# First version of a fused pre-norm graph layer (layer norm, attention and graph convolution over a dense adjacency, sigmoid gates, residual) in Bass with hand-written semaphores on five engines

A Trainium2 kernel in raw Bass, reviewed for correctness before it was run.

## The reference

~~~python
import numpy as np
import jax
import jax.numpy as jnp
def _softmax(x, axis=-1):
    return jax.nn.softmax(x, axis=axis)
def _gelu(x):
    return jax.nn.gelu(x, approximate=True)
def _silu(x):
    return jax.nn.silu(x)
def _sigmoid(x):
    return jax.nn.sigmoid(x)
def _layernorm(x, axis=-1, eps=1e-05):
    m = jnp.mean(x, axis=axis, keepdims=True)
    v = jnp.var(x, axis=axis, keepdims=True)
    return (x - m) / jnp.sqrt(v + eps)
def _scatter_add(tgt, idx, src, axis=0):
    return tgt.at[idx].add(src)
def _segment_sum(src, seg, n):
    return jax.ops.segment_sum(src, seg, n)
kernel_name = 'mk_adj_preln_d1_adj_r2_ff9b28'
def setup_inputs(seed: int=0):
    np.random.seed(seed)
    _w = jnp.asarray
    def _rec_inputs():
        import jax
        import jax.numpy as jnp
        _gk = jax.random.key(seed)
        x = -0.0005963 + 1.001 * jax.random.normal(jax.random.fold_in(_gk, 1), (2048, 256), jnp.float32)
        _w = (1.0 + jnp.arange(2048, dtype=jnp.float32)) ** (-0.5)
        _w = _w / _w.mean()
        _pij = jnp.clip(0.0078125 * _w[:, None] * _w[None, :], 0.0, 1.0)
        _a = jax.random.uniform(jax.random.fold_in(_gk, 2), (2048, 2048)) < _pij
        _af = _a.astype(jnp.float32)
        adj = _af
        return (x, adj)
    x, adj = _rec_inputs()
    def _L0_gnn_setup():
        import jax, jax.numpy as jnp
        import numpy as np
        N = 3072
        D_IN = 256
        D_OUT = 256
        DENSITY = 0.005
        key = jax.random.key(seed)
        ks = jax.random.split(key, 12)
        x = jax.random.normal(ks[0], (N, D_IN), dtype=jnp.float32)
        adj_a = (jax.random.uniform(ks[1], (N, N)) < DENSITY).astype(jnp.float32)
        adj_b = (jax.random.uniform(ks[2], (N, N)) < DENSITY).astype(jnp.float32)
        W_sa = jax.random.normal(ks[3], (D_IN, D_OUT), dtype=jnp.float32) * (1.414 / np.sqrt(D_IN + D_OUT))
        a_sa = jax.random.normal(ks[4], (1, 2 * D_OUT), dtype=jnp.float32) * (1.414 / np.sqrt(1 + 2 * D_OUT))
        stdv = 1.0 / np.sqrt(D_OUT)
        W_gcnb = jax.random.uniform(ks[5], (D_IN, D_OUT), minval=-stdv, maxval=stdv, dtype=jnp.float32)
        b_gcnb = jax.random.uniform(ks[6], (D_OUT,), minval=-stdv, maxval=stdv, dtype=jnp.float32)
        s = 1.0 / np.sqrt(2 * D_IN)
        Wa = jax.random.uniform(ks[7], (1, 2 * D_IN), minval=-s, maxval=s, dtype=jnp.float32)
        ba = jax.random.uniform(ks[8], (1,), minval=-s, maxval=s, dtype=jnp.float32)
        Wb = jax.random.uniform(ks[9], (1, 2 * D_IN), minval=-s, maxval=s, dtype=jnp.float32)
        bb = jax.random.uniform(ks[10], (1,), minval=-s, maxval=s, dtype=jnp.float32)
        return {'x': x, 'adj_a': adj_a, 'adj_b': adj_b, 'W_sa': W_sa, 'a_sa': a_sa, 'W_gcnb': W_gcnb, 'b_gcnb': b_gcnb, 'Wa': Wa, 'ba': ba, 'Wb': Wb, 'bb': bb}
    _L0_gnn_all = _L0_gnn_setup()
    _L0_gnn_in = {k: v for k, v in _L0_gnn_all.items() if k in ('W_sa', 'a_sa', 'W_gcnb', 'b_gcnb', 'Wa', 'ba', 'Wb', 'bb')}
    del _L0_gnn_all
    return {'x': x, 'adj': adj, 'L0_gnn_W_sa': _L0_gnn_in['W_sa'], 'L0_gnn_a_sa': _L0_gnn_in['a_sa'], 'L0_gnn_W_gcnb': _L0_gnn_in['W_gcnb'], 'L0_gnn_b_gcnb': _L0_gnn_in['b_gcnb'], 'L0_gnn_Wa': _L0_gnn_in['Wa'], 'L0_gnn_ba': _L0_gnn_in['ba'], 'L0_gnn_Wb': _L0_gnn_in['Wb'], 'L0_gnn_bb': _L0_gnn_in['bb']}
def reference(x, adj, L0_gnn_W_sa, L0_gnn_a_sa, L0_gnn_W_gcnb, L0_gnn_b_gcnb, L0_gnn_Wa, L0_gnn_ba, L0_gnn_Wb, L0_gnn_bb):
    import jax
    import jax.numpy as jnp
    def _L0_gnn_ref(x, adj_a, adj_b, W_sa, a_sa, W_gcnb, b_gcnb, Wa, ba, Wb, bb):
        import jax, jax.numpy as jnp
        import numpy as np
        N = 3072
        D_IN = 256
        D_OUT = 256
        DENSITY = 0.005
        type_sum_a = adj_a @ x
        type_sum_b = adj_b @ x
        attn_a = jax.nn.sigmoid(jnp.concatenate([type_sum_a, x], axis=1) @ Wa.T + ba)
        attn_b = jax.nn.sigmoid(jnp.concatenate([type_sum_b, x], axis=1) @ Wb.T + bb)
        h = x @ W_sa
        Hd = h.shape[1]
        s_left = h @ a_sa[0, :Hd]
        s_right = h @ a_sa[0, Hd:]
        scores = s_left[:, None] + s_right[None, :]
        e = jnp.where(adj_a != 0, jnp.exp(-jax.nn.leaky_relu(scores, 0.01)), 0.0)
        attn = e / (jnp.sum(e, axis=1, keepdims=True) + 1e-05)
        x_a = attn @ h
        x_b = adj_b @ (x @ W_gcnb) + b_gcnb
        return jax.nn.sigmoid(attn_a * x_a + attn_b * x_b)
    h = jnp.maximum(_layernorm(x, axis=-1), 0.0)
    x = x + _L0_gnn_ref(h, adj, adj, L0_gnn_W_sa, L0_gnn_a_sa, L0_gnn_W_gcnb, L0_gnn_b_gcnb, L0_gnn_Wa, L0_gnn_ba, L0_gnn_Wb, L0_gnn_bb)
    return x
_drawn_inputs = setup_inputs
def setup_inputs(seed=0):
    import zlib
    import numpy as np
    out = dict(_drawn_inputs(seed))
    spreads = {}
    factors = {'L0_gnn_W_sa': 2.942, 'L0_gnn_a_sa': 8.0, 'L0_gnn_b_gcnb': 23.426, 'L0_gnn_Wa': 4.262}
    for name, (base, spread) in spreads.items():
        noise = np.random.default_rng([zlib.crc32(name.encode()), seed]).standard_normal(out[name].shape)
        drawn = base * np.exp(spread * noise) if base else spread * noise
        out[name] = jnp.asarray(drawn.astype(out[name].dtype))
    for name, factor in factors.items():
        out[name] = (out[name] * factor).astype(out[name].dtype)
    return out
~~~

## The kernel

A first version; none has passed the check yet.

The kernel computes the whole layer in one launch. It normalises x, transposes it on the PE, forms all projections as fp16 high and low pairs, then streams the adjacency in chunks of 256 target nodes. The attention weight is factored so that the per-row factor exp(-0.01·s_left) cancels in the normalisation, which leaves one exponential per element and a `min` against a per-source value. ACT, DVE and PE work on different chunks through a ring of four buffers and two sets of four PSUM banks, and the sigmoids are evaluated as tanh.

~~~python
from contextlib import ExitStack
import math
import concourse.bass as bass
from concourse import mybir
F32 = mybir.dt.float32
F16 = mybir.dt.float16
I32 = mybir.dt.int32
ALU = mybir.AluOpType
ACT = mybir.ActivationFunctionType
P = 128
N = 2048
D = 256
NT = N // P
KT = D // P
GT = 4
NG = NT // GT
CW = 256
NCH = N // CW
TPC = CW // P
NP = NT // 2
RING = 4
BANK = 512
LO = 2.0 ** 11
H0_SCALE = 2.0 ** 6
W_SCALE = LO / H0_SCALE
E_SCALE = 2.0 ** 6
LOG_E = math.log(E_SCALE * LO)
LN_EPS = 1e-5
RSQRT_STEPS = 12
SUM_EPS = 1e-5
SL, SR, UA, UB, CA, CB = range(6)
NX = 6
C_AVEC, C_GATE, C_BAB, C_BIAS = 0, 4, 12, 14
C_END = C_BIAS + D
def build(nc, x, adj_t, weights, consts, out):
    with ExitStack() as ctx:
        def sb(name, shape, dt):
            return ctx.enter_context(nc.sbuf_tensor(name, shape, dt))
        def sem(name):
            return ctx.enter_context(nc.semaphore(name))
        ps = ctx.enter_context(nc.psum_tensor("ps", [P, 8, BANK], F32))
        w_sb = sb("w_sb", [P, KT, 3, D], F32)
        c_sb = sb("c_sb", [P, C_END], F32)
        w_hi = sb("w_hi", [P, KT, 2, D], F16)
        w_lo = sb("w_lo", [P, KT, 2, D], F16)
        wx = sb("wx", [P, KT, NX], F32)
        wx_hi = sb("wx_hi", [P, KT, NX], F16)
        wx_lo = sb("wx_lo", [P, KT, NX], F16)
        wrep_hi = sb("wrep_hi", [P, KT, P], F16)
        wrep_lo = sb("wrep_lo", [P, KT, P], F16)
        ident = sb("ident", [P, P], F32)
        x_sb = sb("x_sb", [P, NT, D], F32)
        stats = sb("stats", [P, NT, 6], F32)
        mean_var = sb("mean_var", [P, NT, 2], F32)
        rstd = sb("rstd", [P, NG, GT], F32)
        rs_v = sb("rs_v", [P, NG, GT], F32)
        rs_a = sb("rs_a", [P, NG, GT], F32)
        xn = sb("xn", [P, 2, GT, D], F32)
        h0t_hi = sb("h0t_hi", [P, KT, N], F16)
        h0t_lo = sb("h0t_lo", [P, KT, N], F16)
        mv_hi = sb("mv_hi", [P, NT, 2, D + 2], F16)
        mv_lo = sb("mv_lo", [P, NT, 2, D + 2], F16)
        exs = sb("exs", [P, NT, NX], F32)
        exp_arg = sb("exp_arg", [P, NT, 2], F32)
        exp_val = sb("exp_val", [P, NT, 2], F32)
        neg_sr = sb("neg_sr", [P, NT], F32)
        gate_c = sb("gate_c", [P, NT, 2], F32)
        sl_row = sb("sl_row", [P, N], F32)
        adj16 = sb("adj16", [P, 2, NT, CW], F16)
        e_raw = sb("e_raw", [P, RING, 2, CW], F32)
        e_msk = sb("e_msk", [P, RING, 2, CW], F32)
        e_hi = sb("e_hi", [P, 2, NT, CW], F16)
        e_lo = sb("e_lo", [P, 2, NT, CW], F16)
        low_a = sb("low_a", [P, 2, D + 2], F32)
        low_b = sb("low_b", [P, 2, D + 2], F32)
        sum_a = sb("sum_a", [P, 2, D + 2], F32)
        sum_b = sb("sum_b", [P, 2, D + 2], F32)
        small = sb("small", [P, 2, 8], F32)
        part_a = sb("part_a", [P, 2, D], F32)
        part_b = sb("part_b", [P, 2, D], F32)
        logit = sb("logit", [P, 2, D], F32)
        tanh_v = sb("tanh_v", [P, 2, D], F32)
        res = sb("res", [P, 2, D], F32)
        w_landed = sem("w_landed")
        c_landed = sem("c_landed")
        x_landed = [sem(f"x_landed{g}") for g in range(NG)]
        adj_landed = [[sem(f"adj_landed{s}{h}") for h in range(2)] for s in range(2)]
        ident_ready = sem("ident_ready")
        wl_product = sem("wl_product")
        wx_scaled = sem("wx_scaled")
        wx_high = sem("wx_high")
        wx_ready = sem("wx_ready")
        w_high = sem("w_high")
        w_ready = sem("w_ready")
        ones_ready = sem("ones_ready")
        stats_done = sem("stats_done")
        moments_done = sem("moments_done")
        rstd_done = sem("rstd_done")
        normed = sem("normed")
        xh_ready = sem("xh_ready")
        turned = sem("turned")
        h0t_high = sem("h0t_high")
        h0t_ready = sem("h0t_ready")
        sl_product = sem("sl_product")
        sl_ready = sem("sl_ready")
        narrow_product = sem("narrow_product")
        narrow_copied = sem("narrow_copied")
        narrow_high = sem("narrow_high")
        narrow_ready = sem("narrow_ready")
        exp_args = sem("exp_args")
        exp_vals = sem("exp_vals")
        eps_ready = sem("eps_ready")
        wide_product = sem("wide_product")
        wide_high = sem("wide_high")
        wide_ready = sem("wide_ready")
        exp_done = sem("exp_done")
        masked = sem("masked")
        e_high = sem("e_high")
        e_ready = sem("e_ready")
        banks_free = sem("banks_free")
        tile_done = sem("tile_done")
        low_copied = sem("low_copied")
        summed = sem("summed")
        gate_arg = sem("gate_arg")
        den_done = sem("den_done")
        rden_done = sem("rden_done")
        gate_tanh = sem("gate_tanh")
        gates_done = sem("gates_done")
        scaled = sem("scaled")
        logits_done = sem("logits_done")
        tanh_done = sem("tanh_done")
        res_ready = sem("res_ready")
        stored = [sem(f"stored{q}") for q in range(TPC)]
        adj_v = adj_t.rearrange("(j p) i -> p j i", p=P)
        x_v = x.rearrange("(t p) d -> p t d", p=P)
        def t_bank(g, k):
            return ps[:, 2 * (g % 2) + k, :]
        def wide_bank(t):
            return ps[:, 4 + t % 2, :].rearrange("p (m d) -> p m d", m=2)
        sl_bank = ps[:, 6, :]
        narrow_bank = ps[:, 7, 0:8 * GT].rearrange("p (t n) -> p t n", n=8)
        wl_bank = ps[:, 7, 0:2 * KT].rearrange("p (k n) -> p k n", k=KT)
        def out_bank(q, b):
            return ps[:, 4 * q + b, :]
        block = ctx.enter_context(nc.Block())
        @block.sync
        def _(sp):
            sp.dma_start(c_sb[:, :], consts).then_inc(c_landed, 16)
            for g in range(NG):
                sp.dma_start(x_sb[:, g * GT:(g + 1) * GT, :], x_v[:, g * GT:(g + 1) * GT, :]).then_inc(x_landed[g], 16)
            with sp.Fori(0, NCH) as c:
                for q in range(TPC):
                    sp.wait_ge(res_ready, c * TPC + q + 1)
                    sp.dma_start(out[bass.ds((c * TPC + q) * P, P), :], res[:, q, :]).then_inc(stored[q], 16)
            for q in range(TPC):
                sp.wait_ge(stored[q], 16 * NCH)
        @block.gpsimd
        def _(pool):
            def load_adj(slot, c):
                for half in range(2):
                    js = slice(half * NT // 2, (half + 1) * NT // 2)
                    pool.dma_start(adj16[:, slot, js, :], adj_v[:, js, bass.ds(c * CW, CW)])\
                        .then_inc(adj_landed[slot][half], 16)
            pool.memset(ident[:, :], 0.0).then_inc(ident_ready, 1)
            load_adj(0, 0)
            pool.wait_ge(ident_ready, 1)
            pool.affine_select(out=ident[:, :], in_=ident[:, :], compare_op=ALU.not_equal, fill=1.0,
                               base=0, pattern=[[-1, P]], channel_multiplier=1).then_inc(ident_ready, 1)
            load_adj(1, 1)
            for g in range(NG):
                pool.wait_ge(normed, (g + 1) * GT)
                xs = x_sb[:, g * GT:(g + 1) * GT, :]
                pool.tensor_scalar(xs, xs, 0.5, None, ALU.add).then_inc(xh_ready, 1)
            with pool.Fori(0, NCH // 2 - 1) as r:
                for slot in range(2):
                    pool.wait_ge(tile_done, r * 2 * TPC + (slot + 1) * TPC)
                    load_adj(slot, r * 2 + slot + 2)
        def exp_pair(act, c_slot, c, p, n):
            if n is not None:
                act.wait_ge(masked, n - RING + 1)
            for u in range(2):
                j = 2 * p + u
                ins = act.activation(e_raw[:, p % RING, u, :], sl_row[:, bass.ds(c * CW, CW)], ACT.Exp,
                                     bias=neg_sr[:, j:j + 1], scale=-0.99 / LO)
            ins.then_inc(exp_done, 1)
        def high_pair(act, c_slot, p, n):
            act.wait_ge(masked, n + 1)
            act.activation(e_hi[:, c_slot, 2 * p:2 * p + 2, :], e_msk[:, p % RING, :, :], ACT.Copy,
                           scale=1.0 / LO).then_inc(e_high, 1)
        def mask_pair(dve, c_slot, p, n, wait_ring):
            dve.wait_ge(exp_done, n + 1)
            if wait_ring:
                dve.wait_ge(e_high, n - RING + 1)
            for u in range(2):
                j = 2 * p + u
                ins = dve.scalar_tensor_tensor(out=e_msk[:, p % RING, u, :], in0=e_raw[:, p % RING, u, :],
                                               scalar=exp_val[:, j, 0:1], in1=adj16[:, c_slot, j, :],
                                               op0=ALU.min, op1=ALU.mult)
            ins.then_inc(masked, 1)
        def low_pair(dve, c_slot, p, n):
            dve.wait_ge(e_high, n + 1)
            dve.scalar_tensor_tensor(out=e_lo[:, c_slot, 2 * p:2 * p + 2, :], in0=e_hi[:, c_slot, 2 * p:2 * p + 2, :],
                                     scalar=-LO, in1=e_msk[:, p % RING, :, :],
                                     op0=ALU.mult, op1=ALU.add).then_inc(e_ready, 1)
        def act_low(act, q, n):
            act.wait_ge(tile_done, n + 1)
            act.activation(low_a[:, q, 0:D + 1], out_bank(q, 1)[:, 0:D + 1], ACT.Copy, scale=1.0 / LO)
            act.activation(low_b[:, q, :], out_bank(q, 3)[:, 0:D + 2], ACT.Copy, scale=1.0 / LO).then_inc(low_copied, 1)
        def act_gates(act, q, n):
            act.wait_ge(gate_arg, n + 1)
            act.activation(small[:, q, 2:4], small[:, q, 0:2], ACT.Tanh, scale=0.5).then_inc(gate_tanh, 1)
        def act_tanh(act, q, n):
            act.wait_ge(logits_done, n + 1)
            act.activation(tanh_v[:, q, :], logit[:, q, :], ACT.Tanh, scale=0.5).then_inc(tanh_done, 1)
        def dve_sum(dve, q, n, t):
            dve.wait_ge(low_copied, n + 1)
            dve.tensor_tensor(sum_b[:, q, :], low_b[:, q, :], out_bank(q, 2)[:, 0:D + 2], ALU.add)
            dve.tensor_tensor(sum_a[:, q, 0:D + 1], low_a[:, q, 0:D + 1], out_bank(q, 0)[:, 0:D + 1], ALU.add)\
                .then_inc(banks_free, 1)
            dve.wait_ge(banks_free, n + 1 + TPC)
            dve.tensor_tensor(small[:, q, 0:2], sum_b[:, q, D:D + 2], gate_c[:, t, :], ALU.add).then_inc(gate_arg, 1)
            dve.tensor_tensor(small[:, q, 4:5], sum_a[:, q, D:D + 1], exp_val[:, t, 1:2], ALU.add).then_inc(den_done, 1)
            dve.tensor_tensor(part_b[:, q, :], sum_b[:, q, 0:D], c_sb[:, C_BIAS:C_END], ALU.add)
            dve.wait_ge(den_done, n + 1)
            dve.reciprocal(small[:, q, 5:6], small[:, q, 4:5]).then_inc(rden_done, 1)
        def dve_logits(dve, q, n):
            dve.wait_ge(gate_tanh, n + 1)
            dve.tensor_scalar(small[:, q, 6:8], small[:, q, 2:4], 0.5, 0.5, ALU.mult, ALU.add).then_inc(gates_done, 1)
            dve.wait_ge(gates_done, n + 1)
            dve.wait_ge(rden_done, n + 1)
            dve.tensor_scalar(part_a[:, q, :], sum_a[:, q, 0:D], small[:, q, 5:6], small[:, q, 6:7],
                              ALU.mult, ALU.mult).then_inc(scaled, 1)
            dve.wait_ge(scaled, n + 1)
            dve.scalar_tensor_tensor(out=logit[:, q, :], in0=part_b[:, q, :], scalar=small[:, q, 7:8],
                                     in1=part_a[:, q, :], op0=ALU.mult, op1=ALU.add).then_inc(logits_done, 1)
        def dve_result(dve, q, n, t, stores):
            dve.wait_ge(tanh_done, n + 1)
            if stores is not None:
                dve.wait_ge(stored[q], stores)
            dve.scalar_tensor_tensor(out=res[:, q, :], in0=tanh_v[:, q, :], scalar=0.5, in1=x_sb[:, t, :],
                                     op0=ALU.mult, op1=ALU.add).then_inc(res_ready, 1)
        @block.scalar
        def _(act):
            act.dma_start(w_sb[:, :, :, :], weights).then_inc(w_landed, 16)
            act.wait_ge(w_landed, 16)
            for k in range(KT):
                act.activation(w_hi[:, k, :, :], w_sb[:, k, 1:3, :], ACT.Copy, scale=W_SCALE).then_inc(w_high, 1)
            for g in range(NG):
                tg = slice(g * GT, (g + 1) * GT)
                cols = slice(g * GT * P, (g + 1) * GT * P)
                act.wait_ge(turned, g + 1)
                for k in range(KT):
                    act.activation(h0t_hi[:, k, cols], t_bank(g, k), ACT.Relu).then_inc(h0t_high, 1)
                act.wait_ge(sl_product, g + 1)
                act.activation(sl_row[:, cols], sl_bank, ACT.Copy).then_inc(sl_ready, 1)
                act.wait_ge(exp_args, g + 1)
                act.activation(exp_val[:, tg, :], exp_arg[:, tg, :], ACT.Exp).then_inc(exp_vals, 1)
                act.wait_ge(sl_ready, g + 1)
                for p in range(2 * g, 2 * g + 2):
                    exp_pair(act, 0, 0, p, p if p >= RING else None)
                for t in range(g * GT, (g + 1) * GT):
                    act.wait_ge(wide_product, t + 1)
                    act.activation(mv_hi[:, t, :, 0:D], wide_bank(t), ACT.Copy, scale=1.0 / LO).then_inc(wide_high, 1)
                for p in range(2 * g, 2 * g + 2):
                    high_pair(act, 0, p, p)
            def step(slot, c, tiles):
                act.wait_ge(tile_done, (c - 1) * TPC)
                for p in range(NP):
                    exp_pair(act, slot, c, p, c * NP + p)
                    if p:
                        high_pair(act, slot, p - 1, c * NP + p - 1)
                    for at, q, n in tiles:
                        if p == at:
                            act_low(act, q, n)
                        if p == at + 1:
                            act_gates(act, q, n)
                        if p == at + 2:
                            act_tanh(act, q, n)
                high_pair(act, slot, NP - 1, c * NP + NP - 1)
            step(1, 1, [(4, 0, 0)])
            with act.Fori(0, NCH // 2 - 1) as r:
                for s in range(2):
                    step(s, r * 2 + s + 2, [(0, 1, r * 2 * TPC + s * TPC + 1), (4, 0, r * 2 * TPC + s * TPC + 2)])
            for n in range(NT - 3, NT):
                act_low(act, n % 2, n)
                act_gates(act, n % 2, n)
                act_tanh(act, n % 2, n)
        @block.vector
        def _(dve):
            def rsqrt(g):
                v, y, a = (rs_v[:, g, :], rstd[:, g, :], rs_a[:, g, :])
                chain = [g * RSQRT_STEPS]
                def then(ins):
                    ins.then_inc(rstd_done, 1)
                    chain[0] += 1
                    dve.wait_ge(rstd_done, chain[0])
                then(dve.tensor_scalar(v, mean_var[:, g * GT:(g + 1) * GT, 1], LN_EPS, H0_SCALE ** -2, ALU.add, ALU.mult))
                then(dve.tensor_scalar(a.bitcast(I32), v.bitcast(I32), 1, None, ALU.logical_shift_right))
                then(dve.tensor_scalar(y.bitcast(I32), a.bitcast(I32), -1.0, float(0x5f3759df), ALU.mult, ALU.add))
                for _ in range(3):
                    then(dve.tensor_tensor(a, y, y, ALU.mult))
                    then(dve.scalar_tensor_tensor(out=a, in0=a, scalar=-0.5, in1=v, op0=ALU.mult, op1=ALU.mult))
                    then(dve.scalar_tensor_tensor(out=y, in0=a, scalar=1.5, in1=y, op0=ALU.add, op1=ALU.mult))
            def norm_group(g):
                tg = slice(g * GT, (g + 1) * GT)
                dve.wait_ge(x_landed[g], 16)
                for t in range(g * GT, (g + 1) * GT):
                    dve.bn_stats(stats[:, t, :], x_sb[:, t, :]).then_inc(stats_done, 1)
                for t in range(g * GT, (g + 1) * GT):
                    dve.wait_ge(stats_done, t + 1)
                    dve.bn_aggr(mean_var[:, t, :], stats[:, t, :]).then_inc(moments_done, 1)
                dve.wait_ge(moments_done, (g + 1) * GT)
                rsqrt(g)
                if g >= 2:
                    dve.wait_ge(turned, g - 1)
                for t in range(g * GT, (g + 1) * GT):
                    dve.tensor_scalar(xn[:, g % 2, t % GT, :], x_sb[:, t, :], mean_var[:, t, 0:1], rstd[:, g, t % GT:t % GT + 1],
                                      ALU.subtract, ALU.mult).then_inc(normed, 1)
            dve.memset(mv_hi[:, :, 0, D:D + 1], 1.0)
            dve.memset(mv_hi[:, :, 0, D + 1:D + 2], 0.0).then_inc(ones_ready, 1)
            dve.wait_ge(c_landed, 16)
            dve.tensor_scalar(wx[:, :, UA:UA + 4], c_sb[:, C_GATE:C_GATE + 4 * KT].rearrange("p (k n) -> p k n", k=KT),
                              W_SCALE, None, ALU.mult).then_inc(wx_scaled, 1)
            dve.wait_ge(wl_product, 1)
            dve.tensor_scalar(wx[:, :, 0:2], wl_bank, W_SCALE, None, ALU.mult).then_inc(wx_scaled, 1)
            dve.wait_ge(wx_scaled, 2)
            dve.tensor_copy(wx_hi[:, :, :], wx[:, :, :]).then_inc(wx_high, 1)
            dve.wait_ge(wx_high, 1)
            dve.tensor_tensor(wx_lo[:, :, :], wx[:, :, :], wx_hi[:, :, :], ALU.subtract).then_inc(wx_ready, 1)
            dve.wait_ge(wx_ready, 1)
            for k in range(KT):
                dve.tensor_copy(wrep_hi[:, k, :], wx_hi[:, k, SL:SL + 1].broadcast_to([P, P]))
                dve.tensor_copy(wrep_lo[:, k, :], wx_lo[:, k, SL:SL + 1].broadcast_to([P, P])).then_inc(wx_ready, 1)
            for k in range(KT):
                dve.wait_ge(w_high, k + 1)
                dve.scalar_tensor_tensor(out=w_lo[:, k, :, :], in0=w_sb[:, k, 1:3, :], scalar=W_SCALE,
                                         in1=w_hi[:, k, :, :], op0=ALU.mult, op1=ALU.subtract).then_inc(w_ready, 1)
            norm_group(0)
            for g in range(NG):
                tg = slice(g * GT, (g + 1) * GT)
                cols = slice(g * GT * P, (g + 1) * GT * P)
                if g + 1 < NG:
                    norm_group(g + 1)
                for k in range(KT):
                    dve.wait_ge(h0t_high, g * KT + k + 1)
                    dve.scalar_tensor_tensor(out=h0t_lo[:, k, cols], in0=t_bank(g, k), scalar=0.0,
                                             in1=h0t_hi[:, k, cols], op0=ALU.max, op1=ALU.subtract).then_inc(h0t_ready, 1)
                dve.wait_ge(narrow_product, g + 1)
                dve.tensor_copy(exs[:, tg, :], narrow_bank[:, :, 0:NX]).then_inc(narrow_copied, 1)
                dve.wait_ge(narrow_copied, g + 1)
                dve.tensor_scalar(exp_arg[:, tg, 0], exs[:, tg, SR], -0.01 / LO, LOG_E, ALU.mult, ALU.add)
                dve.tensor_scalar(exp_arg[:, tg, 1], exs[:, tg, SL], 0.01 / LO, None, ALU.mult)
                dve.tensor_scalar(neg_sr[:, tg], exs[:, tg, SR], -1.0 / LO, LOG_E, ALU.mult, ALU.add).then_inc(exp_args, 1)
                dve.tensor_scalar(mv_hi[:, tg, 1, D:D + 2], exs[:, tg, UA:UA + 2], 1.0 / LO, None, ALU.mult)\
                    .then_inc(narrow_high, 1)
                for m in range(2):
                    dve.tensor_scalar(gate_c[:, tg, m], exs[:, tg, CA + m], 1.0 / LO, c_sb[:, C_BAB + m:C_BAB + m + 1],
                                      ALU.mult, ALU.add)
                dve.wait_ge(narrow_high, g + 1)
                dve.scalar_tensor_tensor(out=mv_lo[:, tg, 1, D:D + 2], in0=mv_hi[:, tg, 1, D:D + 2], scalar=-LO,
                                         in1=exs[:, tg, UA:UA + 2], op0=ALU.mult, op1=ALU.add).then_inc(narrow_ready, 1)
                dve.wait_ge(exp_vals, g + 1)
                dve.tensor_scalar(exp_val[:, tg, 1], exp_val[:, tg, 1], SUM_EPS * E_SCALE, None, ALU.mult)\
                    .then_inc(eps_ready, 1)
                dve.wait_ge(adj_landed[0][g // 2], 16)
                for p in range(2 * g, 2 * g + 2):
                    mask_pair(dve, 0, p, p, p >= RING)
                for t in range(g * GT, (g + 1) * GT):
                    dve.wait_ge(wide_high, t + 1)
                    dve.scalar_tensor_tensor(out=mv_lo[:, t, :, 0:D], in0=mv_hi[:, t, :, 0:D], scalar=-LO,
                                             in1=wide_bank(t), op0=ALU.mult, op1=ALU.add).then_inc(wide_ready, 1)
                for p in range(2 * g, 2 * g + 2):
                    low_pair(dve, 0, p, p)
            dve.wait_ge(wide_ready, NT)
            dve.wait_ge(sl_ready, NG)
            dve.engine_nop().then_inc(banks_free, TPC)
            dve.wait_ge(eps_ready, NG)
            dve.wait_ge(xh_ready, NG)
            def step(slot, c, landed, tiles):
                for p in range(NP):
                    if p % (NP // 2) == 0:
                        dve.wait_ge(adj_landed[slot][p // (NP // 2)], landed)
                    mask_pair(dve, slot, p, c * NP + p, True)
                    if p:
                        low_pair(dve, slot, p - 1, c * NP + p - 1)
                    for at, q, n, t, stores in tiles:
                        if p == at:
                            dve_sum(dve, q, n, t)
                        if p == at + 1:
                            dve_logits(dve, q, n)
                        if p == at + 2:
                            dve_result(dve, q, n, t, stores)
                low_pair(dve, slot, NP - 1, c * NP + NP - 1)
            step(1, 1, 16, [(4, 0, 0, 0, None)])
            for r in range(NCH // 2 - 1):
                for s in range(2):
                    c = 2 * r + s + 2
                    n = (c - 2) * TPC + 1
                    step(s, c, 16 * (c // 2 + 1), [(0, 1, n, n, 16 * (c - 2)), (4, 0, n + 1, n + 1, 16 * (c - 1))])
            for n in range(NT - 3, NT):
                dve_sum(dve, n % 2, n, n)
                dve_logits(dve, n % 2, n)
                dve_result(dve, n % 2, n, n, 16 * (n // TPC))
        @block.tensor
        def _(pe):
            def turn_group(g):
                pe.wait_ge(normed, (g + 1) * GT)
                if g >= 2:
                    pe.wait_ge(h0t_ready, (g - 1) * KT)
                for k in range(KT):
                    for t in range(GT):
                        ins = pe.transpose(t_bank(g, k)[:, t * P:(t + 1) * P], xn[:, g % 2, t, k * P:(k + 1) * P], ident[:, :])
                ins.then_inc(turned, 1)
            pe.wait_ge(c_landed, 16)
            pe.wait_ge(w_landed, 16)
            for k in range(KT):
                for m in range(KT):
                    ins = pe.matmul(wl_bank[:, k, :], w_sb[:, m, 0, k * P:(k + 1) * P],
                                    c_sb[:, C_AVEC + 2 * m:C_AVEC + 2 * m + 2], start=(m == 0), stop=(m == KT - 1))
            ins.then_inc(wl_product, 1)
            pe.wait_ge(ident_ready, 2)
            turn_group(0)
            for g in range(NG):
                cols = slice(g * GT * P, (g + 1) * GT * P)
                if g + 1 < NG:
                    turn_group(g + 1)
                if g == 0:
                    pe.wait_ge(wx_ready, 1 + KT)
                pe.wait_ge(h0t_ready, (g + 1) * KT)
                if g >= 1:
                    pe.wait_ge(sl_ready, g)
                three = [(k, a, b) for k in range(KT) for a, b in ((0, 0), (0, 1), (1, 0))]
                for i, (k, a, b) in enumerate(three):
                    ins = pe.matmul(sl_bank, (wrep_hi, wrep_lo)[a][:, k, :], (h0t_hi, h0t_lo)[b][:, k, cols],
                                    start=(i == 0), stop=(i == len(three) - 1))
                ins.then_inc(sl_product, 1)
                if g >= 1:
                    pe.wait_ge(narrow_copied, g)
                for t in range(g * GT, (g + 1) * GT):
                    for i, (k, a, b) in enumerate(three):
                        ins = pe.matmul(narrow_bank[:, t % GT, 0:NX], (h0t_hi, h0t_lo)[a][:, k, t * P:(t + 1) * P],
                                        (wx_hi, wx_lo)[b][:, k, :], start=(i == 0), stop=(i == len(three) - 1))
                ins.then_inc(narrow_product, 1)
                if g == 0:
                    pe.wait_ge(w_ready, KT)
                for t in range(g * GT, (g + 1) * GT):
                    if t >= 2:
                        pe.wait_ge(wide_ready, t - 1)
                    for i, (k, a, b) in enumerate(three):
                        ins = pe.matmul(wide_bank(t), (h0t_hi, h0t_lo)[a][:, k, t * P:(t + 1) * P],
                                        (w_hi, w_lo)[b][:, k, :, :], start=(i == 0), stop=(i == len(three) - 1))
                    ins.then_inc(wide_product, 1)
            pe.wait_ge(wide_ready, NT)
            pe.wait_ge(narrow_ready, NG)
            pe.wait_ge(ones_ready, 1)
            def tile(slot, q, c):
                cols = slice(q * P, (q + 1) * P)
                pe.wait_ge(banks_free, c * TPC + q + 1)
                if q == 0:
                    pe.wait_ge(adj_landed[slot][0], (c // 2) * 16 + 16 if isinstance(c, int) else c * 8 + 16 - 8 * slot)
                    pe.wait_ge(adj_landed[slot][1], (c // 2) * 16 + 16 if isinstance(c, int) else c * 8 + 16 - 8 * slot)
                for j in range(NT):
                    pe.matmul(out_bank(q, 2)[:, 0:D + 2], adj16[:, slot, j, cols], mv_hi[:, j, 1, :],
                              start=(j == 0), stop=(j == NT - 1))
                    pe.matmul(out_bank(q, 3)[:, 0:D + 2], adj16[:, slot, j, cols], mv_lo[:, j, 1, :],
                              start=(j == 0), stop=(j == NT - 1))
                for j in range(NT):
                    if q == 0 and j % 2 == 0:
                        pe.wait_ge(e_ready, c * NP + j // 2 + 1)
                    pe.matmul(out_bank(q, 1)[:, 0:D + 1], e_lo[:, slot, j, cols], mv_hi[:, j, 0, 0:D + 1],
                              start=(j == 0), stop=False)
                    pe.matmul(out_bank(q, 1)[:, 0:D], e_hi[:, slot, j, cols], mv_lo[:, j, 0, 0:D],
                              start=False, stop=(j == NT - 1), skip_group_check=True)
                    ins = pe.matmul(out_bank(q, 0)[:, 0:D + 1], e_hi[:, slot, j, cols], mv_hi[:, j, 0, 0:D + 1],
                                    start=(j == 0), stop=(j == NT - 1))
                ins.then_inc(tile_done, 1)
            with pe.Fori(0, NCH // 2) as r:
                for slot in range(2):
                    for q in range(TPC):
                        tile(slot, q, r * 2 + slot)
def kernel(x, adj, L0_gnn_W_sa, L0_gnn_a_sa, L0_gnn_W_gcnb, L0_gnn_b_gcnb, L0_gnn_Wa, L0_gnn_ba, L0_gnn_Wb, L0_gnn_bb):
    import numpy as np
    import concourse.bacc as bacc
    from concourse.bass_utils import run_bass_kernel_spmd
    x, adj, w_sa, a_sa, w_g, b_g, w_a, b_a, w_b, b_b = (np.asarray(a) for a in (
        x, adj, L0_gnn_W_sa, L0_gnn_a_sa, L0_gnn_W_gcnb, L0_gnn_b_gcnb, L0_gnn_Wa, L0_gnn_ba, L0_gnn_Wb, L0_gnn_bb))
    weights = np.stack([w_sa.T, w_sa, w_g]).reshape(3, KT, P, D).transpose(2, 1, 0, 3)
    a_vec = a_sa.reshape(2, KT, P).transpose(2, 1, 0).reshape(P, 2 * KT)
    halves = np.stack([w_a.reshape(2, D)[0], w_b.reshape(2, D)[0], w_a.reshape(2, D)[1], w_b.reshape(2, D)[1]])
    gates = halves.reshape(4, KT, P).transpose(2, 1, 0).reshape(P, 4 * KT)
    rows = [np.broadcast_to(v.reshape(1, -1), (P, v.size)) for v in (b_a, b_b, b_g)]
    consts = np.concatenate([a_vec, gates, *rows], axis=1)
    arrays = {"x": x, "adj_t": adj.T, "weights": weights, "consts": consts}
    arrays = {f"in_{k}": np.ascontiguousarray(v) for k, v in arrays.items()}
    nc = bacc.Bacc("TRN2", target_bir_lowering=False, num_devices=1)
    args = [nc.dram_tensor(k, v.shape, mybir.dt.from_np(v.dtype), kind="ExternalInput").ap() for k, v in arrays.items()]
    out = nc.dram_tensor("out", (N, D), F32, kind="ExternalOutput").ap()
    build(nc, *args, out)
    got = run_bass_kernel_spmd(nc, [arrays], core_ids=[0])
    return got.results[0]["out"]
~~~

## The check

The check is the build for the chip, then a run in the instruction-level simulator with its race detector on. The run must end, and the outputs must be finite and agree with the reference within bounds. The ways it can end:

A. it passes
B. a data race: two accesses to the same memory (SBUF, PSUM or DRAM) that nothing orders, a PSUM bank conflict among them
C. a semaphore race: a wait that different increments can meet, or an increment or clear that is not ordered with a wait and can change what the wait sees
D. deadlock or hang: instructions wait on each other for ever, whether the build finds the cycle, the simulator stops, or the run times out
E. NaN or inf turns up in an output or on the way
F. wrong values: finite, but they differ from the reference by more than the check allows
G. a read of memory that was never written or still holds another tile's data, or an access out of bounds
H. the build refuses the kernel: no space, an operand or instruction that the hardware rules do not allow, or a check of the builder such as low-precision accumulation
I. the chip stops the program with an error

## The review, before the run

**Space and shapes.** The SBUF tensors add up to about 181 KB per partition, inside the usable 208 KiB, and PSUM is exactly eight banks. Every matmul output fits one bank. The f32 to f16 adjacency load is issued from GpSimd, the queue that may cast.

**PSUM.**
- `t_bank` alternates between banks 0-1 and 2-3. It is freed by `h0t_ready`, which follows ACT's `h0t_high`.
- The wide banks are freed by `pe.wait_ge(wide_ready, t - 1)`, and bank 7 by `narrow_copied`.
- The switch to output tiles is covered by `wide_ready`, `sl_ready` and the `engine_nop` that adds 2 to `banks_free`.
- Tile n waits for `banks_free` ≥ n+1, which for n ≥ 2 means `dve_sum(n-2)` has finished. ACT reads banks 1 and 3 before `low_copied`; DVE reads 2 and 0 after it. No collision was found.
- In bank 1 the 257-column group is opened by the e_lo matmul and stopped only by a 256-column matmul with `skip_group_check=True`. The arithmetic is right, but the group bookkeeping is unusual.

**Rings and chunks.**
- `e_raw` is rewritten after `masked` ≥ n-3. `e_msk` is rewritten after `e_high` ≥ n-3, and its low-half read is covered by DVE's wait for `exp_done` ≥ n+1, since ACT has by then waited for `masked` ≥ n-1 in `high_pair`.
- `e_hi` and `e_lo` slots are protected by `act.wait_ge(tile_done, (c - 1) * TPC)`, and DVE inherits that through `e_high`.
- Adjacency reload waits for both tiles of the old chunk. PE's expression `c * 8 + 16 - 8 * slot` gives 16r+16, equal to DVE's `16 * (c // 2 + 1)`.

**Counts and progress.** ACT's n = 4r+2s+1 equals DVE's (c-2)·2+1. The first `step` covers tile 0, the loops cover tiles 1 to 12 and the tails cover 13 to 15. Store waits for n = 13, 14, 15 are 96, 112, 112, matching earlier stores per slot. The prologue and the p = 4, 5, 6 handshakes can always advance.

**Same-engine reads after writes.** The rsqrt chain has 12 counted steps. `narrow_copied`, `narrow_high`, `banks_free`, `den_done`, `rden_done`, `gates_done` and `scaled` cover other DVE dependences. `part_b` is complete before `rden_done`, because the reciprocal follows it.

**Algebra.** The scale 64·32 = 2^11 is undone consistently. The epsilon is multiplied by 64·exp(0.01·s_left), as the factoring needs. Gate columns, bias columns and tanh halves match the reference. Dropped low×low terms are about 2^-22.

**Numeric range, the least trusted place.** `exp_pair` evaluates `ACT.Exp` with `scale=-0.99 / LO` and bias `neg_sr` = -s_right + `LOG_E` before anything clamps it.
- W_sa has standard deviation about 0.184 and a_sa about 0.50, so each entry of W·a has about 16·0.184·0.50 = 1.47.
- Over 256 rectified unit normals, s_left and s_right each spread by about 16·0.584·1.47 = 13.7 across nodes. Each also has a common offset with deviation near 9.4.
- The extreme of 2048 nodes lies about 3.4 deviations out, near 47. The exponential is dense over all (i, j), so the two extremes meet.
- The largest argument is about 0.99·47 + 47 + 11.8 ≈ 105, give or take 15. fp32 exp overflows above 88.7.

So `e_raw` very probably holds inf for some pairs. The following `op0=ALU.min` with `exp_val` restores a finite value before the mask multiplies by zero, so the final output would still be right. If the simulator requires finite intermediates, the run stops at the Exp. The additive `LOG_E` makes this more likely. Clamping the argument before Exp would have closed it.

**Other doubts.** `engine_nop().then_inc(banks_free, TPC)` increments a compute semaphore by 2, and the bank 1 group might trip a check. The race side looks well closed.

Chances: A 0.31, B 0.06, C 0.02, D 0.03, E 0.41, F 0.04, G 0.03, H 0.09, I 0.01.

Forecast: E

## The result

The version produced NaN or inf.

~~~text
NonfiniteError: dt.float32@sl_row_set:[[2048, 128], [1, 256]]_acted has 1 nonfinite elements, 0.0030517578125%
~~~

## The repair

A later version passed the same check. Against the failing version:

~~~diff
--- before.py
+++ after.py
@@ -28,6 +28,7 @@
 LN_EPS = 1e-5
 RSQRT_STEPS = 12
 SUM_EPS = 1e-5
+SLOPE = 0.01
 SL, SR, UA, UB, CA, CB = range(6)
 NX = 6
 C_AVEC, C_GATE, C_BAB, C_BIAS = 0, 4, 12, 14
@@ -61,11 +62,13 @@
         mv_hi = sb("mv_hi", [P, NT, 2, D + 2], F16)
         mv_lo = sb("mv_lo", [P, NT, 2, D + 2], F16)
         exs = sb("exs", [P, NT, NX], F32)
-        exp_arg = sb("exp_arg", [P, NT, 2], F32)
-        exp_val = sb("exp_val", [P, NT, 2], F32)
-        neg_sr = sb("neg_sr", [P, NT], F32)
+        sr_col = sb("sr_col", [P, NT], F32)
+        factor_arg = sb("factor_arg", [P, NT, 2], F32)
+        factor = sb("factor", [P, NT, 2], F32)
+        log_e = sb("log_e", [P, 1], F32)
         gate_c = sb("gate_c", [P, NT, 2], F32)
-        sl_row = sb("sl_row", [P, N], F32)
+        sl_row = sb("sl_row", [P, N + CW], F32)
+        sl_now = sb("sl_now", [P, 2, CW], F32)
         adj16 = sb("adj16", [P, 2, NT, CW], F16)
         e_raw = sb("e_raw", [P, RING, 2, CW], F32)
         e_msk = sb("e_msk", [P, RING, 2, CW], F32)
@@ -103,16 +106,18 @@
         h0t_ready = sem("h0t_ready")
         sl_product = sem("sl_product")
         sl_ready = sem("sl_ready")
+        sl_now_ready = sem("sl_now_ready")
         narrow_product = sem("narrow_product")
         narrow_copied = sem("narrow_copied")
         narrow_high = sem("narrow_high")
         narrow_ready = sem("narrow_ready")
-        exp_args = sem("exp_args")
-        exp_vals = sem("exp_vals")
+        factor_args = sem("factor_args")
+        factors_done = sem("factors_done")
         eps_ready = sem("eps_ready")
         wide_product = sem("wide_product")
         wide_high = sem("wide_high")
         wide_ready = sem("wide_ready")
+        relu_done = sem("relu_done")
         exp_done = sem("exp_done")
         masked = sem("masked")
         e_high = sem("e_high")
@@ -175,14 +180,21 @@
                 for slot in range(2):
                     pool.wait_ge(tile_done, r * 2 * TPC + (slot + 1) * TPC)
                     load_adj(slot, r * 2 + slot + 2)
-        def exp_pair(act, c_slot, c, p, n):
+        def relu_pair(act, c_slot, p, n):
             if n is not None:
                 act.wait_ge(masked, n - RING + 1)
             for u in range(2):
                 j = 2 * p + u
-                ins = act.activation(e_raw[:, p % RING, u, :], sl_row[:, bass.ds(c * CW, CW)], ACT.Exp,
-                                     bias=neg_sr[:, j:j + 1], scale=-0.99 / LO)
-            ins.then_inc(exp_done, 1)
+                ins = act.activation(e_raw[:, p % RING, u, :], sl_now[:, c_slot, :], ACT.Relu,
+                                     bias=sr_col[:, j:j + 1], scale=1.0 / LO)
+            ins.then_inc(relu_done, 1)
+        def exp_pair(act, p, n):
+            act.wait_ge(relu_done, n + 1)
+            act.activation(e_raw[:, p % RING, :, :], e_raw[:, p % RING, :, :], ACT.Exp,
+                           bias=log_e[:, 0:1], scale=SLOPE - 1.0)\
+                .then_inc(exp_done, 1)
+        def next_sl(act, c_slot, c):
+            act.activation(sl_now[:, c_slot, :], sl_row[:, bass.ds(c * CW, CW)], ACT.Copy).then_inc(sl_now_ready, 1)
         def high_pair(act, c_slot, p, n):
             act.wait_ge(masked, n + 1)
             act.activation(e_hi[:, c_slot, 2 * p:2 * p + 2, :], e_msk[:, p % RING, :, :], ACT.Copy,
@@ -194,8 +206,8 @@
             for u in range(2):
                 j = 2 * p + u
                 ins = dve.scalar_tensor_tensor(out=e_msk[:, p % RING, u, :], in0=e_raw[:, p % RING, u, :],
-                                               scalar=exp_val[:, j, 0:1], in1=adj16[:, c_slot, j, :],
-                                               op0=ALU.min, op1=ALU.mult)
+                                               scalar=factor[:, j, 0:1], in1=adj16[:, c_slot, j, :],
+                                               op0=ALU.mult, op1=ALU.mult)
             ins.then_inc(masked, 1)
         def low_pair(dve, c_slot, p, n):
             dve.wait_ge(e_high, n + 1)
@@ -219,7 +231,7 @@
                 .then_inc(banks_free, 1)
             dve.wait_ge(banks_free, n + 1 + TPC)
             dve.tensor_tensor(small[:, q, 0:2], sum_b[:, q, D:D + 2], gate_c[:, t, :], ALU.add).then_inc(gate_arg, 1)
-            dve.tensor_tensor(small[:, q, 4:5], sum_a[:, q, D:D + 1], exp_val[:, t, 1:2], ALU.add).then_inc(den_done, 1)
+            dve.tensor_tensor(small[:, q, 4:5], sum_a[:, q, D:D + 1], factor[:, t, 1:2], ALU.add).then_inc(den_done, 1)
             dve.tensor_tensor(part_b[:, q, :], sum_b[:, q, 0:D], c_sb[:, C_BIAS:C_END], ALU.add)
             dve.wait_ge(den_done, n + 1)
             dve.reciprocal(small[:, q, 5:6], small[:, q, 4:5]).then_inc(rden_done, 1)
@@ -253,22 +265,31 @@
                     act.activation(h0t_hi[:, k, cols], t_bank(g, k), ACT.Relu).then_inc(h0t_high, 1)
                 act.wait_ge(sl_product, g + 1)
                 act.activation(sl_row[:, cols], sl_bank, ACT.Copy).then_inc(sl_ready, 1)
-                act.wait_ge(exp_args, g + 1)
-                act.activation(exp_val[:, tg, :], exp_arg[:, tg, :], ACT.Exp).then_inc(exp_vals, 1)
-                act.wait_ge(sl_ready, g + 1)
+                act.wait_ge(factor_args, g + 1)
+                act.activation(factor[:, tg, :], factor_arg[:, tg, :], ACT.Exp).then_inc(factors_done, 1)
+                if g == 0:
+                    act.wait_ge(ones_ready, 2)
+                    act.wait_ge(sl_ready, 1)
+                    next_sl(act, 0, 0)
+                    act.wait_ge(sl_now_ready, 1)
                 for p in range(2 * g, 2 * g + 2):
-                    exp_pair(act, 0, 0, p, p if p >= RING else None)
+                    relu_pair(act, 0, p, p if p >= RING else None)
+                for p in range(2 * g, 2 * g + 2):
+                    exp_pair(act, p, p)
                 for t in range(g * GT, (g + 1) * GT):
                     act.wait_ge(wide_product, t + 1)
                     act.activation(mv_hi[:, t, :, 0:D], wide_bank(t), ACT.Copy, scale=1.0 / LO).then_inc(wide_high, 1)
                 for p in range(2 * g, 2 * g + 2):
                     high_pair(act, 0, p, p)
-            def step(slot, c, tiles):
+            def step(slot, c, tiles, more=True):
+                act.wait_ge(sl_now_ready, c + 1)
                 act.wait_ge(tile_done, (c - 1) * TPC)
                 for p in range(NP):
-                    exp_pair(act, slot, c, p, c * NP + p)
-                    if p:
-                        high_pair(act, slot, p - 1, c * NP + p - 1)
+                    relu_pair(act, slot, p, c * NP + p)
+                    if p >= 1:
+                        exp_pair(act, p - 1, c * NP + p - 1)
+                    if p >= 2:
+                        high_pair(act, slot, p - 2, c * NP + p - 2)
                     for at, q, n in tiles:
                         if p == at:
                             act_low(act, q, n)
@@ -276,7 +297,13 @@
                             act_gates(act, q, n)
                         if p == at + 2:
                             act_tanh(act, q, n)
+                exp_pair(act, NP - 1, c * NP + NP - 1)
+                high_pair(act, slot, NP - 2, c * NP + NP - 2)
                 high_pair(act, slot, NP - 1, c * NP + NP - 1)
+                if more:
+                    next_sl(act, 1 - slot, c + 1)
+            act.wait_ge(sl_ready, NG)
+            next_sl(act, 1, 1)
             step(1, 1, [(4, 0, 0)])
             with act.Fori(0, NCH // 2 - 1) as r:
                 for s in range(2):
@@ -316,7 +343,10 @@
                 for t in range(g * GT, (g + 1) * GT):
                     dve.tensor_scalar(xn[:, g % 2, t % GT, :], x_sb[:, t, :], mean_var[:, t, 0:1], rstd[:, g, t % GT:t % GT + 1],
                                       ALU.subtract, ALU.mult).then_inc(normed, 1)
+            dve.memset(log_e[:, :], LOG_E)
+            dve.memset(sl_row[:, N:N + CW], 0.0).then_inc(ones_ready, 1)
             dve.memset(mv_hi[:, :, 0, D:D + 1], 1.0)
+            dve.memset(mv_lo[:, :, 0, D:D + 2], 0.0)
             dve.memset(mv_hi[:, :, 0, D + 1:D + 2], 0.0).then_inc(ones_ready, 1)
             dve.wait_ge(c_landed, 16)
             dve.tensor_scalar(wx[:, :, UA:UA + 4], c_sb[:, C_GATE:C_GATE + 4 * KT].rearrange("p (k n) -> p k n", k=KT),
@@ -348,9 +378,9 @@
                 dve.wait_ge(narrow_product, g + 1)
                 dve.tensor_copy(exs[:, tg, :], narrow_bank[:, :, 0:NX]).then_inc(narrow_copied, 1)
                 dve.wait_ge(narrow_copied, g + 1)
-                dve.tensor_scalar(exp_arg[:, tg, 0], exs[:, tg, SR], -0.01 / LO, LOG_E, ALU.mult, ALU.add)
-                dve.tensor_scalar(exp_arg[:, tg, 1], exs[:, tg, SL], 0.01 / LO, None, ALU.mult)
-                dve.tensor_scalar(neg_sr[:, tg], exs[:, tg, SR], -1.0 / LO, LOG_E, ALU.mult, ALU.add).then_inc(exp_args, 1)
+                dve.tensor_scalar(sr_col[:, tg], exs[:, tg, SR], 1.0 / LO, None, ALU.mult)
+                dve.tensor_scalar(factor_arg[:, tg, 0], exs[:, tg, SR], -SLOPE / LO, None, ALU.mult)
+                dve.tensor_scalar(factor_arg[:, tg, 1], exs[:, tg, SL], SLOPE / LO, None, ALU.mult).then_inc(factor_args, 1)
                 dve.tensor_scalar(mv_hi[:, tg, 1, D:D + 2], exs[:, tg, UA:UA + 2], 1.0 / LO, None, ALU.mult)\
                     .then_inc(narrow_high, 1)
                 for m in range(2):
@@ -359,9 +389,8 @@
                 dve.wait_ge(narrow_high, g + 1)
                 dve.scalar_tensor_tensor(out=mv_lo[:, tg, 1, D:D + 2], in0=mv_hi[:, tg, 1, D:D + 2], scalar=-LO,
                                          in1=exs[:, tg, UA:UA + 2], op0=ALU.mult, op1=ALU.add).then_inc(narrow_ready, 1)
-                dve.wait_ge(exp_vals, g + 1)
-                dve.tensor_scalar(exp_val[:, tg, 1], exp_val[:, tg, 1], SUM_EPS * E_SCALE, None, ALU.mult)\
-                    .then_inc(eps_ready, 1)
+                dve.wait_ge(factors_done, g + 1)
+                dve.tensor_scalar(factor[:, tg, 1], factor[:, tg, 1], SUM_EPS * E_SCALE, None, ALU.mult).then_inc(eps_ready, 1)
                 dve.wait_ge(adj_landed[0][g // 2], 16)
                 for p in range(2 * g, 2 * g + 2):
                     mask_pair(dve, 0, p, p, p >= RING)
@@ -452,7 +481,7 @@
                     ins.then_inc(wide_product, 1)
             pe.wait_ge(wide_ready, NT)
             pe.wait_ge(narrow_ready, NG)
-            pe.wait_ge(ones_ready, 1)
+            pe.wait_ge(ones_ready, 2)
             def tile(slot, q, c):
                 cols = slice(q * P, (q + 1) * P)
                 pe.wait_ge(banks_free, c * TPC + q + 1)
@@ -469,8 +498,8 @@
                         pe.wait_ge(e_ready, c * NP + j // 2 + 1)
                     pe.matmul(out_bank(q, 1)[:, 0:D + 1], e_lo[:, slot, j, cols], mv_hi[:, j, 0, 0:D + 1],
                               start=(j == 0), stop=False)
-                    pe.matmul(out_bank(q, 1)[:, 0:D], e_hi[:, slot, j, cols], mv_lo[:, j, 0, 0:D],
-                              start=False, stop=(j == NT - 1), skip_group_check=True)
+                    pe.matmul(out_bank(q, 1)[:, 0:D + 1], e_hi[:, slot, j, cols], mv_lo[:, j, 0, 0:D + 1],
+                              start=False, stop=(j == NT - 1))
                     ins = pe.matmul(out_bank(q, 0)[:, 0:D + 1], e_hi[:, slot, j, cols], mv_hi[:, j, 0, 0:D + 1],
                                     start=(j == 0), stop=(j == NT - 1))
                 ins.then_inc(tile_done, 1)
~~~

## Why

**Which instruction stopped.** The message names `sl_row` with pattern `[[2048, 128], [1, 256]]`: 128 rows of 2048 elements, 256 columns taken. Only `exp_pair` feeds ScalarE 256 columns of `sl_row`. The write into `sl_row` takes 512 columns from `sl_bank`. The reported 0.0030517578125% is 1/32768, or one element of a 128 × 256 tile.

**The fault.** With s = s_left + s_right, the reference's exponent is min(-s, -0.01·s). Pulling out exp(-0.01·s_left) leaves the smaller of exp(-0.99·s_left - s_right) and exp(-0.01·s_right). The code computes the first for every pair, with nothing limiting it:

`act.activation(e_raw[:, p % RING, u, :], sl_row[:, bass.ds(c * CW, CW)], ACT.Exp, bias=neg_sr[:, j:j + 1], scale=-0.99 / LO)`

When s is strongly negative, this is the branch that will be discarded, and it is the huge one. The bias also carries `LOG_E` = ln(64 · 2048) = 17·ln 2 ≈ 11.78. fp32 exp overflows near 88.72, so the branch overflows once -0.99·s_left - s_right exceeds about 76.9. By the setup's spreads, s_left and s_right each vary by about 13.7 over the nodes. Two tails near 47 then give an argument of about 105, before a common offset that can move it either way. One element in a tile fits such a tail. An unwritten or wrongly indexed `sl_row` would be expected to damage whole columns.

**Why a later clamp did not help.** `mask_pair` applies `op0=ALU.min` with `exp_val`, which would restore a finite weight. It is a separate DVE instruction reading `e_raw`, and the run stops at the Exp result.

**The repair.** It uses -leaky(s) = -0.01·s - 0.99·relu(s).
- `relu_pair` writes Relu(s_left + s_right), with `bias=sr_col[:, j:j + 1]` and `scale=1.0 / LO`.
- `exp_pair` applies Exp with `scale=SLOPE - 1.0` and bias `log_e`. Its argument cannot exceed `LOG_E`, so `e_raw` cannot exceed about 131072.
- `mask_pair` changes `ALU.min` to `ALU.mult` with `factor`, which is exp(-0.01·s_right).
- `LOG_E` leaves `factor_arg`; otherwise it would count twice.

This cures the fault: the weights are the same in exact arithmetic, and the overflowing branch is never computed.

**Lines that serve the repair.**
- `relu_done` and its wait order the Exp after the Relu that wrote the same `e_raw`.
- The extra ACT stage delays `high_pair` to `p - 2` in `step`.
- The `log_e` memset and the added `ones_ready` increment supply the bias.

**Lines that do not bear on the overflow.**
- `sl_now`, `next_sl` and `sl_now_ready` only copy each chunk's row first.
- The `N + CW` padding serves `next_sl`, whose last call has c + 1 = 8 and reads columns 2048 to 2303.
- The `mv_lo` memset, the 257-column second matmul in bank 1 and the dropped `skip_group_check` concern accumulation bookkeeping.

**Not settled.** The message does not say which chunk or pair overflowed, or whether the value was inf or NaN; inf is what the arithmetic gives. Whether the old code would have given right outputs past this point was not run.

## On a chip

By the code, probably little harm: an overflowed Exp, inf or a saturated maximum, would meet `op0=ALU.min` with a finite `exp_val` before the multiplication by the mask. The Trainium skill page on ScalarE activation LUTs says out-of-range inputs are clamped to ±max and special values such as infinities get per-function constants, but does not say what Exp returns for a finite argument above 88.7, and nothing was run on a chip, so this stays unproven.

## The review in hindsight

The review was right in letter and cause. The deciding step was to estimate the Exp argument before the clamp: "`exp_pair` evaluates `ACT.Exp` with `scale=-0.99 / LO` and bias `neg_sr` = -s_right + `LOG_E` before anything clamps it." It took the spreads from the setup's own scale factors and noticed that the Exp covers every (i, j), so the two tails can meet whether or not an edge exists.

It also saw that `op0=ALU.min` would restore a finite value, and so kept the intermediate apart from the output. It left open whether a non-finite intermediate stops the run; the result answered that.

Its two other doubts did not stop this version, since the run stopped at an Exp. The `engine_nop` increment of 2 is unchanged in the version that passed. The flagged bank 1 group was rewritten there, and no run shows whether it would have mattered.

## What to carry to other kernels

When a piecewise function is rewritten as the minimum of two exponentials, bound the argument of the branch that will be discarded, over all pairs and not only the masked-in ones. A later `min` or mask comes after the simulator has seen the overflow. Include scale constants folded into the bias, such as `LOG_E` here, and prefer a form that limits the argument before Exp, as Relu followed by Exp with a negative scale does.
